# A change to a kernel

A Trainium2 kernel in raw Bass. Each change is traced through the code before it is run; then its result is given, and at the end why.

## The inputs

From the reference program:

~~~python
kernel_name = 'mk_xattn_ffn_d2_seqx_r4_1a2755'
~~~

The reference program's inputs, by name, type and shape:

~~~text
x: float32 [4, 512, 256]
ctx_1024: float32 [4, 64, 256]
mask_BxS2_bf1: bool [4, 64]
L0_xattn_Wq: float32 [256, 256]
L0_xattn_Wkv: float32 [256, 512]
L0_xattn_Wout: float32 [256, 256]
L0_ffn_rW1: float32 [128, 256]
L0_ffn_rb1: float32 [128]
L0_ffn_ln_g: float32 [128]
L0_ffn_ln_b: float32 [128]
L0_ffn_rW2: float32 [8, 128]
L0_ffn_rb2: float32 [8]
L0_ffn_qW: float32 [8, 256, 256]
L0_ffn_qb: float32 [8, 256]
L0_ffn_kW: float32 [8, 256, 256]
L0_ffn_kb: float32 [8, 256]
L0_ffn_vW: float32 [8, 256, 256]
L0_ffn_vb: float32 [8, 256]
L0_ffn_oW: float32 [8, 256, 256]
L0_ffn_ob: float32 [8, 256]
L1_xattn_Wq: float32 [256, 256]
L1_xattn_Wk: float32 [256, 256]
L1_xattn_Wv: float32 [256, 256]
L1_xattn_Wo: float32 [256, 256]
L1_xattn_pre_g: float32 [256]
L1_xattn_pre_b: float32 [256]
L1_xattn_ln_g: float32 [256]
L1_xattn_ln_b: float32 [256]
L1_ffn_k0: bool [512, 1024]
L1_ffn_k1: bool [1024, 1024]
L1_ffn_k2: bool [1024, 256]
L1_ffn_s0: float32 []
L1_ffn_s1: float32 []
L1_ffn_s2: float32 []
~~~

## The kernel

This version passes the check below. Parts that the changes do not touch are left out, as marked.

~~~python
from contextlib import ExitStack
import numpy as np
import concourse.bass as bass
# ... lines 4 to 9 stand in the diff
ACT = mybir.ActivationFunctionType
AX = mybir.AxisListType
P = 128
B, S, D = 4, 512, 256
T = B * S // P
TB = S // P
KC = D // P
S2 = 64
NCTX = B * S2
H0, H1 = 16, 8
E, HE, DH = 8, 16, 16
R1 = D // 2
FF = 1024
OC = FF // P
EPS = 1e-5
LOWEST = -3.4028234663852886e38
HC = HE // KC
G4 = 4
RING = 8
Q_PARTS, K_PARTS = (0, 0, 0, 1, 1, 2), (0, 1, 2, 0, 1, 0)
SPLIT_ROWS = len(Q_PARTS) * DH
MAX_ROWS = SPLIT_ROWS + 2
def bcast(ap, axis, n):
    ap = ap.unsqueeze(axis)
    shape = list(ap.shape)
    shape[axis] = n
    return ap.broadcast_to(shape)
def by(ap, n):
    dims = " ".join("abcdef"[:len(ap.shape) - 1])
    return ap.rearrange(f"{dims} (g n) -> {dims} g n", n=n)
class Steps:
    def __init__(self, engine, semaphore):
        self.engine, self.semaphore, self.count = engine, semaphore, 0
    def did(self, instruction):
        instruction.then_inc(self.semaphore, 1)
        self.count += 1
    def wait(self):
        self.engine.wait_ge(self.semaphore, self.count)
CONST_WIDTHS = (("ident", P), ("heads16", H0 // KC), ("heads8", H1 // KC), ("first", E), ("eps", 1), ("one", 1))
CONST = {name: slice(sum(w for _, w in CONST_WIDTHS[:i]), sum(w for _, w in CONST_WIDTHS[:i + 1]))
         for i, (name, _) in enumerate(CONST_WIDTHS)}
NCONST = sum(w for _, w in CONST_WIDTHS)
class Scope:
    def __init__(self, nc, name, stack):
        self.nc, self.name, self.stack = nc, name, stack
    def sem(self, name):
        return self.stack.enter_context(self.nc.semaphore(f"{self.name}_{name}"))
    def sems(self, names):
        return [self.sem(n) for n in names.split()]
    def sb(self, name, shape, dt=F32):
        return self.stack.enter_context(self.nc.sbuf_tensor(f"{self.name}_{name}", shape, dt))
def x_moments(nc, t, steps, b, done=None):
    for k in range(b * TB, (b + 1) * TB):
        steps.did(nc.vector.bn_stats(t.stats[:, k, :], t.x[:, k, :]))
    steps.wait()
    for k in range(b * TB, (b + 1) * TB):
        last = nc.vector.bn_aggr(t.x_mv[:, k, :], t.stats[:, k, :])
    if done:
        last.then_inc(done, 1)
def normalise(nc, t, b, out, src, mv):
    for i in range(TB):
        k = b * TB + i
        last = nc.vector.tensor_scalar(out[:, k, :], src[:, k, :], mv[:, k, 0:1], t.rstd[:, k:k + 1],
                                       ALU.subtract, ALU.mult)
    return last
def prepare_stage(nc, t, io, name, more, x_in, ahead, affine, rounds):
    with ExitStack() as stack:
        sc = Scope(nc, name, stack)
        loaded, own, c_var, c_std, c_normed, c_turned, c_taken = sc.sems(
            "loaded own c_var c_std c_normed c_turned c_taken")
        var_ready, std_ready, xn_ready, turned = sc.sems("var_ready std_ready xn_ready turned")
        xn = sc.sb("xn", [P, T, D])
# ... lines 82 to 90 left out
        def _(sp):
            for out, src in loads:
                sp.dma_start(out[:], src).then_inc(loaded, 16)
            for b, semaphore in enumerate(x_in or ()):
                sp.dma_start(t.x[:, b * TB:(b + 1) * TB, :], io["x"][:, b * TB:(b + 1) * TB, :]).then_inc(semaphore, 16)
            for out, src, semaphore in ahead:
                sp.dma_start(out[:], src).then_inc(semaphore, 16)
        @block.vector
        def _(dve):
            steps = Steps(dve, own)
            def normalised(j, src, mv):
                b = j % B
                dve.wait_ge(std_ready, j + 1)
                steps.did(nc.vector.reciprocal(t.rstd[:, b * TB:(b + 1) * TB], t.std[:, b * TB:(b + 1) * TB]))
                steps.wait()
                normalise(nc, t, b, xn, src, mv).then_inc(xn_ready, 1)
# ... lines 107 to 112 left out
            steps.did(nc.vector.tensor_scalar(t.bound[:], mask[:], 0.5, -LOWEST, ALU.subtract, ALU.mult))
# ... lines 114 to 118 left out
            for b in range(B):
# ... lines 120 to 122 left out
                else:
                    dve.wait_ge(xn_ready, b + 1)
                    for k in range(b * TB, (b + 1) * TB):
                        steps.did(nc.vector.bn_stats(t.stats[:, k, :], xn[:, k, :]))
# ... lines 127 to 130 left out
                if b == 0:
# ... lines 132 to 134 left out
                    for i in range(NCTX // P):
                        last = nc.vector.tensor_scalar(cn[:, i, :], cx[:, i, :], c_mv[:, i, 0:1], c_dev[:, 1, i:i + 1],
                                                       ALU.subtract, ALU.mult)
                    last.then_inc(c_normed, 1)
            for b in range(B):
                if rounds == 2:
                    normalised(B + b, xn, t.mv)
# ... lines 142 to 144 left out
        def _(act):
            def root(b, mv):
                nc.scalar.activation(t.std[:, b * TB:(b + 1) * TB], mv[:, b * TB:(b + 1) * TB, 1], ACT.Sqrt,
                                     bias=t.eps).then_inc(std_ready, 1)
# ... lines 149 to 153 left out
            for b in range(B):
                act.wait_ge(var_ready, b + 1)
                if rounds == 2:
                    act.wait_ge(xn_ready, b + 1)
                root(b, t.mv if rounds == 2 else t.x_mv)
            for c in range(KC):
                act.wait_ge(c_turned, c + 1)
                src = t.ps[:, c, 0:NCTX]
                nc.scalar.copy(t.ctxT[:, c, :], src)
                for a in range(2):
                    last = nc.scalar.copy(t.ctxT2[:, c, :, a, :], src.rearrange("p (b k) -> p b k", b=B))
# ... lines 165 to 169 left out
            for b in range(B):
                for c in range(KC):
                    act.wait_ge(turned, b * KC + c + 1)
                    out, bank = t.xnT[:, c, b * S:(b + 1) * S], t.ps[:, (b * KC + c + 4) % 8, :]
                    if affine is None:
                        nc.scalar.copy(out, bank)
# ... lines 176 to 179 left out
        def _(pe):
            pe.wait_ge(loaded, 16 * len(loads))
            for n, src in enumerate((cx, cn)):
                if n:
                    pe.wait_ge(c_normed, 1)
                for c in range(KC):
                    for i in range(NCTX // P):
                        last = nc.tensor.transpose(t.ps[:, n * KC + c, i * P:(i + 1) * P], src[:, i, c * P:(c + 1) * P],
                                                   t.ident)
                    last.then_inc(c_turned, 1)
            for b in range(B):
                pe.wait_ge(xn_ready, (rounds - 1) * B + b + 1)
                if b == 2:
                    pe.wait_ge(c_taken, 2 * KC)
                for c in range(KC):
                    for i in range(TB):
                        last = nc.tensor.transpose(t.ps[:, (b * KC + c + 4) % 8, i * P:(i + 1) * P],
                                                   xn[:, b * TB + i, c * P:(c + 1) * P], t.ident)
                    last.then_inc(turned, 1)
def layernorm_stage(nc, t, name, load):
    with ExitStack() as stack:
        sc = Scope(nc, name, stack)
        std_ready, xn_ready, turned, inverse = sc.sems("std_ready xn_ready turned inverse")
        xn = sc.sb("xn", [P, T, D])
# ... lines 204 to 208 left out
        def _(dve):
            dve.wait_ge(std_ready, 1)
            nc.vector.reciprocal(t.rstd[:], t.std[:]).then_inc(inverse, 1)
            dve.wait_ge(inverse, 1)
            for b in range(B):
                normalise(nc, t, b, xn, t.x, t.x_mv).then_inc(xn_ready, 1)
        @block.scalar
        def _(act):
            nc.scalar.activation(t.std[:], t.x_mv[:, :, 1], ACT.Sqrt, bias=t.eps).then_inc(std_ready, 1)
            for b in range(B):
                for c in range(KC):
                    act.wait_ge(turned, b * KC + c + 1)
                    nc.scalar.copy(t.xnT[:, c, b * S:(b + 1) * S], t.ps[:, b * KC + c, :])
        @block.tensor
        def _(pe):
            for b in range(B):
                pe.wait_ge(xn_ready, b + 1)
                for c in range(KC):
                    for i in range(TB):
                        last = nc.tensor.transpose(t.ps[:, b * KC + c, i * P:(i + 1) * P],
                                                   xn[:, b * TB + i, c * P:(c + 1) * P], t.ident)
                    last.then_inc(turned, 1)
def context_attention(nc, t, io, name, heads, W, W_in, order, scale, rotary, keys_in, limit, gelu, beside=None):
# ... lines 232 to 235 left out
    with ExitStack() as outer:
        so = Scope(nc, name, outer)
        w = {n: W[:, :, j, :] for j, n in enumerate(order)}
        qT = so.sb("qT", [P, KC, B * S])
# ... lines 240 to 243 left out
        with ExitStack() as stack:
            sc = Scope(nc, f"{name}_qkv", stack)
            v_ready, v_taken, made, taken, zeroed, k_sum, raw_ready, exchanged = sc.sems(
                "v_ready v_taken made taken zeroed k_sum raw_ready exchanged")
            if rotary:
                raw = sc.sb("raw", [P, 2, S])
                part = sc.sb("part", [P, 2, 2, S])
            jobs = [("k", None, c) for c in range(KC)] + [("q", b, c) for b in range(B) for c in range(KC)]
            def width(job):
                return NCTX if job[0] == "k" else S
            def target(job):
                kind, b, c = job
                return kT[:, c, :] if kind == "k" else qT[:, c, b * S:(b + 1) * S]
            block = stack.enter_context(nc.Block())
            @block.tensor
            def _(pe):
# ... lines 260 to 266 left out
                for j in range(len(jobs) + rotary):
                    if j < len(jobs):
# ... lines 269 to 271 left out
                        src = keys_in if kind == "k" else t.xnT
                        for kc in range(KC):
                            rhs = src[:, kc, :] if kind == "k" else src[:, kc, b * S:(b + 1) * S]
                            last = nc.tensor.matmul(t.ps[:, 2 * (j % 4), 0:width(jobs[j])],
                                                    w[kind][:, kc, c * P:(c + 1) * P], rhs, start=kc == 0, stop=kc == KC - 1)
                        last.then_inc(made, 1)
# ... lines 278 to 284 left out
            def _(dve):
# ... lines 286 to 289 left out
                for b in range(B):
                    dve.wait_ge(v_ready, b + 1)
                    for half in range(2):
                        r = slice(half * 64, half * 64 + 64)
                        last = nc.vector.tensor_copy(vd[r, b, :, half, 0:dh],
                                                     by(by(t.ps[r, b, 0:D], 2 * dh), dh)[:, :, half, :])
                    last.then_inc(v_taken, 1)
                if rotary:
                    dve.wait_ge(W_in, 32)
                    for j, job in enumerate(jobs):
# ... lines 300 to 303 left out
                        for a in range(2):
                            if a:
                                dve.wait_ge(exchanged, j + 1)
                            src, table = (raw[:, j % 2, 0:n], t.ps[:, 2 * (j % 4) + 1, 0:n])[a], t.rot[a]
                            out = part[:, j % 2, a, 0:n]
                            if job[0] == "k":
                                src, out, table = by(src, S2), by(out, S2), bcast(table[:, 0:S2], 1, B)
                            last = nc.vector.tensor_tensor(out, src, table, ALU.mult)
# ... lines 312 to 319 left out
            if rotary:
                @block.gpsimd
                def _(pool):
                    for j, job in enumerate(jobs):
                        pool.wait_ge(taken, j + 1)
                        n = width(job)
                        nc.gpsimd.tensor_tensor(target(job), part[:, j % 2, 0, 0:n], part[:, j % 2, 1, 0:n], ALU.add)\
                            .then_inc(k_sum, 1)
            @block.scalar
            def _(act):
                for j, job in enumerate(jobs):
                    act.wait_ge(made, j + 1)
# ... lines 332 to 335 left out
                    nc.scalar.copy(out, t.ps[:, 2 * (j % 4), 0:n]).then_inc(done, 1)
        TURN, LAG, DEEP = 2, 3, 4
        with ExitStack() as stack:
            sc = Scope(nc, f"{name}_attend", stack)
            scores_ready, bounded, max_ready, centred, exp_ready, p_turned, p_evacuated, o_ready, o_taken, \
                rsum_ready, stats_ready = sc.sems("scores_ready bounded max_ready centred exp_ready p_turned p_evacuated o_ready o_taken "
# ... lines 342 to 379 left out
            def _(dve):
                for i in range(T + LAG + gelu):
                    if i < T:
# ... lines 383 to 387 left out
                        if limit is None:
                            b = i // TB
                            for c in range(KC):
                                ins = nc.vector.tensor_tensor(by(out[:, c, :], S2), by(banks[:, c, :], S2),
# ... lines 392 to 396 left out
                        nc.vector.tensor_reduce(mx[:, i % DEEP, :], by(prob[:, i % DEEP, :], S2), AX.X, ALU.max)\
                            .then_inc(max_ready, 1)
                    if LAG <= i < T + LAG:
                        j = i - LAG
                        dve.wait_ge(o_ready, j + 1)
                        sums = by(t.ps[:, 6 + j % 2, 0:heads * (dh + 1)], dh + 1)
# ... lines 403 to 406 left out
                        nc.vector.tensor_tensor(by(o[:, j, :], dh), sums[:, :, 0:dh], bcast(rsum[:, j % 2, :], 2, dh),
# ... lines 408 to 418 left out
            def _(pool):
                for i in range(T):
                    pool.wait_ge(max_ready, i + 1)
                    pr = by(prob[:, i % DEEP, :], S2)
                    nc.gpsimd.tensor_tensor(pr, pr, bcast(mx[:, i % DEEP, :], 2, S2), ALU.subtract).then_inc(centred, 1)
            @block.scalar
            def _(act):
                for i in range(T + TURN):
                    if i >= TURN:
# ... lines 428 to 432 left out
                        nc.scalar.copy(probT[:, j % 2, :].rearrange("p (a n) -> p a n", a=n), t.ps[:, 4:4 + n, :])\
# ... lines 434 to 439 left out
def project_stage(nc, t, io, name, o, w_out):
    with ExitStack() as stack:
        sc = Scope(nc, name, stack)
        own, turned, evacuated, y_ready, y_added = sc.sems("own turned evacuated y_ready y_added")
# ... lines 444 to 446 left out
        def _(pe):
            for i in range(T + 1):
                if i < T:
# ... lines 450 to 453 left out
                    last.then_inc(turned, 1)
                if i:
                    j = i - 1
                    pe.wait_ge(evacuated, j + 1)
                    if j >= 2:
                        pe.wait_ge(y_added, j - 1)
# ... lines 460 to 462 left out
                    last.then_inc(y_ready, 1)
        @block.scalar
        def _(act):
            for i in range(T):
                act.wait_ge(turned, i + 1)
                if i >= 2:
                    act.wait_ge(y_ready, i - 1)
                nc.scalar.copy(oT[:, i % 2, :], t.ps[:, i % 2, 0:KC * P]).then_inc(evacuated, 1)
        @block.vector
        def _(dve):
            steps = Steps(dve, own)
            for j in range(T):
                dve.wait_ge(y_ready, j + 1)
                nc.vector.tensor_tensor(t.x[:, j, :], t.x[:, j, :], t.ps[:, 2 + j % 2, 0:D], ALU.add).then_inc(y_added, 1)
                if j % TB == TB - 1:
                    dve.wait_ge(y_added, j + 1)
                    x_moments(nc, t, steps, j // TB)
def gelu_stage(nc, t, io, name, o, w_out):
    HELD = 6
    with ExitStack() as stack:
        sc = Scope(nc, name, stack)
        cols_in, own, std_ready, inverse, normed, turned, evacuated, returned, v_added, y_ready, gelu_ready, \
            x_added = sc.sems("cols_in own std_ready inverse normed turned evacuated returned v_added y_ready gelu_ready x_added")
# ... lines 486 to 493 left out
        def _(pe):
            for i in range(T + 1):
                if i < T:
# ... lines 497 to 501 left out
                    last.then_inc(turned, 1)
                if i:
# ... lines 504 to 515 left out
                    last.then_inc(y_ready, 1)
        @block.scalar
        def _(act):
            nc.scalar.activation(t.std[:], t.mv[:, :, 1], ACT.Sqrt, bias=t.eps).then_inc(std_ready, 1)
            act.wait_ge(cols_in, 16)
            for i in range(T + 1):
                if i < T:
                    act.wait_ge(turned, i + 1)
                    if i >= 2:
                        act.wait_ge(y_ready, i - 1)
# ... lines 526 to 529 left out
                if i:
                    j = i - 1
                    act.wait_ge(y_ready, j + 1)
# ... lines 533 to 542 left out
        def _(dve):
            steps = Steps(dve, own)
            dve.wait_ge(std_ready, 1)
            nc.vector.reciprocal(t.rstd[:], t.std[:]).then_inc(inverse, 1)
            dve.wait_ge(inverse, 1)
            for b in range(B):
                normalise(nc, t, b, o, o, t.mv).then_inc(normed, 1)
# ... lines 550 to 560 left out
def round_steps(n):
    now, before, after, later = (0 <= m < PAIRS for m in (n, n - 1, n + 1, n + 2))
    at = {}
    def put(on, slot, place, *step):
        if on:
            at.setdefault((slot, place), []).append(step)
    for g in range(HE // G4):
        last = g == HE // G4 - 1
# ... lines 569 to 586 left out
    if n == -2:
        for b, slot in enumerate((1, 3, 4, 7)):
            put(True, slot, 0, "route_hidden", None, b)
        put(True, 9, 0, "route_norm", None, None)
    if n == -1:
        for b, slot in enumerate((0, 1, 2, 3)):
# ... lines 593 to 600 left out
    steps = []
# ... lines 602 to 613 left out
MISC_AT = {step: i for i, step in enumerate(MISC_LIST)}
ROUTE_LIST = [s for n in (-2, -1) for s in round_steps(n)
              if s[0] in ("route_hidden", "route_turn", "route_logits", "route_gates", "route_bias")]
ROUTE_AT = {(kind, a): i for i, (kind, _, a) in enumerate(ROUTE_LIST)}
# ... lines 618 to 641 left out
        for kind, m, arg in round_steps(self.n):
# ... lines 643 to 663 left out
class ExpertWeights:
    def __init__(self, sc, io):
        self.buffers = [sc.sb(n, [P, w]) for n, w in (("wqk", QW), ("wv", VW), ("wo", KC * D))]
        self.semaphores = sc.sems("wqk_in wv_in wo_in")
        self.sources = [io[n] for n in ("e_qk", "e_v", "e_o")]
    def load_first(self, sp):
        for buffer, src, semaphore in zip(self.buffers, self.sources, self.semaphores):
            sp.dma_start(buffer[:], src[0]).then_inc(semaphore, 16)
def expert_stage(nc, t, io, weights):
    with ExitStack() as stack:
        sc = Scope(nc, "experts", stack)
        wqk_in, wv_in, wo_in = weights.semaphores
        qk_moved, max_moved = sc.sems("qk_moved0 qk_moved1"), sc.sems("max_moved0 max_moved1")
        max_scores, maxed, scores, exped, summed, out_taken = sc.sems("max_scores maxed scores exped summed out_taken")
        misc_made, added, high_ready, rest_ready, mid_ready, low_ready, max_high, max_split, inverse, normed, \
            gate_ready, k_ones, v_ones, v_taken, turned_taken, sum_clear, own = sc.sems(
                "misc_made added high_ready rest_ready mid_ready low_ready max_high max_split inverse normed "
                "gate_ready k_ones v_ones v_taken turned_taken sum_clear own")
        wqk, wv, wo = weights.buffers
        qs = [sc.sb(f"qs{i}", [MAX_ROWS, HE, S], BF16) for i in range(2)]
        ks = [sc.sb(f"ks{i}", [MAX_ROWS, HE, S], BF16) for i in range(2)]
        parts = sc.sb("parts", [P, 4, 3, S], BF16)
        rest = sc.sb("rest", [P, 2, S])
        vs = [sc.sb(f"vs{i}", [P, TB, HE, DH + 1]) for i in range(2)]
        prob = sc.sb("prob", [P, RING, TB, S])
        out_sb = sc.sb("out_sb", [P, S])
        rinv = sc.sb("rinv", [P, TB, G4])
        on = sc.sb("on", [P, TB, D])
        onT = sc.sb("onT", [P, KC, S])
        nmx = sc.sb("nmx", [P, TB, HE])
        nm = sc.sb("nm", [HC, 2, S], BF16)
        gate = sc.sb("gate", [P, TB])
        ROUTE_HEAD = RING - 4
        assert T * R1 == TB * S and T * P == TB * S
# ... lines 698 to 704 left out
        r_w1, r_lg, r_pr, r_cand = by(r_w1, R1), by(r_lg, E), by(r_pr, E), by(r_cand, E)
        r_pick = r_pick.rearrange("p (a k e) -> p a k e", a=2, e=E)
        r_loads = ((r_w1, io["rW1"]), (r_rows, io["r_rows"]), (r_cols, io["r_cols"]), (r_ob[0:E, :], io["ob"]))
        r_loaded, r_made, r_hidden, r_var, r_std, r_normed, r_relu, r_logits, r_centred, r_exp, r_gates, r_turned, r_bias \
            = sc.sems("r_loaded r_made r_hidden r_var r_std r_normed r_relu r_logits r_centred r_exp r_gates r_turned r_bias")
# ... lines 710 to 730 left out
        def _(sp):
# ... lines 732 to 737 left out
            def move_split(r, m, c):
                r.wait(low_ready, project_count, m, 2 * c + 1)
                for a, (dst, order) in enumerate(((qs[m % 2], Q_PARTS), (ks[m % 2], K_PARTS))):
                    for g, part in enumerate(order):
                        sp.dma_start(dst[g * DH:(g + 1) * DH, c * HC:(c + 1) * HC, :], parts[:, 2 * c + a, part, :])\
# ... lines 743 to 765 left out
            for out, src in r_loads:
                sp.dma_start(out, src).then_inc(r_loaded, 16)
            Rounds(sp, nc, {"start": start, "row_max": step, "project": projected, "end": end})
        @block.tensor
        def _(pe):
# ... lines 771 to 780 left out
            def route_hidden(r, _, b):
# ... lines 782 to 784 left out
                for i in range(TB):
                    k = b * TB + i
                    for kc in range(KC):
                        last = nc.tensor.matmul(route_bank("route_hidden", b)[:, i * R1:(i + 1) * R1],
                                                t.xnT[:, kc, k * P:(k + 1) * P], r_w1[:, kc, :],
# ... lines 790 to 874 left out
            def project(r, m, a):
# ... lines 876 to 879 left out
                for kc in range(KC):
                    col = ((w * KC + c) * KC + kc) * P
                    last = nc.tensor.matmul(SH, wqk[:, col:col + P], t.xnT[:, kc, (m % B) * S:(m % B + 1) * S],
                                            start=kc == 0, stop=kc == KC - 1)
                last.then_inc(misc_made, 1)
            def project_v(r, m, half):
# ... lines 886 to 888 left out
                for i in range(2):
                    tok = (m % B) * S + (2 * half + i) * P
                    for kc in range(KC):
                        last = nc.tensor.matmul(SH[:, i * D:(i + 1) * D], t.xnT[:, kc, tok:tok + P],
# ... lines 893 to 911 left out
        def _(act):
# ... lines 913 to 917 left out
            def route_turn(r, _, b):
                act.wait_ge(r_made, ROUTE_AT["route_turn", b] + 1)
                nc.scalar.activation(r_hT[:, b * S:(b + 1) * S], route_bank("route_turn", b), ACT.Relu,
# ... lines 921 to 925 left out
            def route_gates(r, _, b):
                act.wait_ge(r_made, ROUTE_AT["route_gates", b] + 1)
                nc.scalar.copy(r_gT[:, b * S:(b + 1) * S], route_bank("route_gates", b)[0:E, :]).then_inc(r_turned, 1)
# ... lines 929 to 938 left out
            def project(r, m, a):
# ... lines 940 to 944 left out
                nc.scalar.activation(parts[:, a, 0, :], SH, ACT.Identity, bias=bias).then_inc(high_ready, 1)
            def values(r, m, a):
# ... lines 947 to 953 left out
                nc.scalar.copy(out_sb[:], OUT).then_inc(out_taken, 1)
            def turn_norm(r, m, c):
                r.wait(misc_made, misc_count, m, "turn_norm", c)
                nc.scalar.copy(onT[:, c, :], SH).then_inc(turned_taken, 1)
# ... lines 958 to 961 left out
        def _(dve):
# ... lines 963 to 967 left out
            def project(r, m, a):
# ... lines 969 to 974 left out
                nc.vector.scalar_tensor_tensor(rest[:, a % 2, :], SH, bias, parts[:, a, 0, :], ALU.add, ALU.subtract)\
                    .then_inc(rest_ready, 1)
            def project_v(r, m, half):
# ... lines 978 to 980 left out
                for i in range(2):
                    last = nc.vector.tensor_tensor(vs[m % 2][:, 2 * half + i, :, 0:DH], by(SH[:, i * D:(i + 1) * D], DH),
                                                   by(wv[:, KC * D:VW], DH), ALU.add)
                last.then_inc(v_taken, 1)
            def row_max(r, m, c):
# ... lines 986 to 988 left out
                elif m >= 1:
# ... lines 990 to 994 left out
                nc.vector.tensor_tensor(nm[:, 1, :], SH[0:HC, :], nm[:, 0, :], ALU.subtract).then_inc(max_split, 1)
            def turn_out(r, m, g):
# ... lines 997 to 1000 left out
                for q in range(TB):
                    last = nc.vector.tensor_tensor(by(on[:, q, g * G4 * DH:(g + 1) * G4 * DH], DH), heads[:, q, :, 0:DH],
# ... lines 1003 to 1023 left out
            def route_hidden(r, _, b):
                ks = range(b * TB, (b + 1) * TB)
                dve.wait_ge(r_made, ROUTE_AT["route_hidden", b] + 1)
                nc.vector.tensor_tensor(r_h[:, b * TB:(b + 1) * TB, :], by(route_bank("route_hidden", b), R1),
# ... lines 1028 to 1035 left out
            def route_norm(r, _, a):
                dve.wait_ge(r_std, B)
                step(nc.vector.reciprocal(t.rstd[:], t.std[:]))
                for k in range(T):
                    last = nc.vector.tensor_scalar(r_h[:, k, :], r_h[:, k, :], t.mv[:, k, 0:1], t.rstd[:, k:k + 1],
                                                   ALU.subtract, ALU.mult)
                    if k % TB == TB - 1:
                        last.then_inc(r_normed, 1)
            def largest(n):
                step(nc.vector.tensor_reduce(r_one, r_lg, AX.X, ALU.max))
                step(nc.vector.tensor_tensor(r_cand, r_lg, bcast(r_one, 2, E), ALU.is_equal))
                step(nc.vector.tensor_tensor(r_cand, r_cand, bcast(t.const[:, CONST["first"]], 1, T), ALU.mult))
                step(nc.vector.tensor_reduce(r_one, r_cand, AX.X, ALU.max))
                step(nc.vector.tensor_tensor(r_pick[:, n, :, :], r_cand, bcast(r_one, 2, E), ALU.is_equal))
            def route_pick(r, _, i):
                if i == 0:
                    dve.wait_ge(r_made, ROUTE_AT["route_logits", None] + 1)
                    nc.vector.tensor_tensor(r_lg, by(route_bank("route_logits", None)[:, 0:T * E], E),
                                            bcast(r_rows[:, R1:R1 + E], 1, T), ALU.add).then_inc(r_logits, 1)
                    dve.wait_ge(r_logits, 1)
                    step(nc.vector.tensor_reduce(r_one, r_lg, AX.X, ALU.max))
                    nc.vector.tensor_tensor(r_lg, r_lg, bcast(r_one, 2, E), ALU.subtract).then_inc(r_centred, 1)
                if i == 1:
                    dve.wait_ge(r_exp, 1)
                    step(nc.vector.tensor_reduce(r_one, r_pr, AX.X, ALU.add))
                    step(nc.vector.reciprocal(r_one, r_one))
                    step(nc.vector.tensor_tensor(r_pr, r_pr, bcast(r_one, 2, E), ALU.mult))
                if i == 2:
                    step(nc.vector.tensor_copy(r_lg, r_pr))
                    largest(0)
                if i == 3:
                    step(nc.vector.tensor_scalar(r_cand, r_pick[:, 0, :, :], -2.0, None, ALU.mult))
                    step(nc.vector.tensor_tensor(r_lg, r_lg, r_cand, ALU.add))
                if i == 4:
                    largest(1)
                if i == 5:
                    step(nc.vector.tensor_tensor(r_cand, r_pick[:, 0, :, :], r_pick[:, 1, :, :], ALU.add))
                    step(nc.vector.tensor_tensor(r_pr, r_pr, r_cand, ALU.mult))
                    step(nc.vector.tensor_reduce(r_one, r_pr, AX.X, ALU.add))
                    step(nc.vector.reciprocal(r_one, r_one))
                    nc.vector.tensor_tensor(t.gates[:].rearrange("p e k -> p k e"), r_pr, bcast(r_one, 2, E), ALU.mult)\
                        .then_inc(r_gates, 1)
            def route_bias(r, _, j):
                dve.wait_ge(r_made, ROUTE_AT["route_bias", j] + 1)
                xs = t.x[:, 2 * j:2 * j + 2, :]
                nc.vector.tensor_tensor(xs, xs, by(route_bank("route_bias", j), D), ALU.add).then_inc(r_bias, 1)
            steps = Steps(dve, own)
            nc.vector.memset(OUT, 0.0).then_inc(sum_clear, 1)
            for i in range(2):
                nc.vector.memset(vs[i][:, :, :, DH:DH + 1], 1.0).then_inc(v_ones, 1)
            Rounds(dve, nc, {"maxima": maxima, "project": project, "project_v": project_v, "row_max": row_max,
                             "turn_out": turn_out, "add": add, "route_hidden": route_hidden, "route_norm": route_norm,
                             "route_pick": route_pick, "route_bias": route_bias})
        @block.gpsimd
        def _(pool):
            def project(r, m, a):
                r.wait(rest_ready, project_count, m, a)
                if m >= 1:
                    r.wait(qk_moved[a // 2], moved_count, m - 1)
                nc.gpsimd.tensor_tensor(parts[:, a, 1, :], rest[:, a % 2, :], t.one.broadcast_to([P, S]), ALU.mult)\
                    .then_inc(mid_ready, 1)
                r.wait(mid_ready, project_count, m, a)
                if m >= 2 and a % 2:
                    r.wait(scores, score_count, m - 2, HC * (a // 2 + 1) - 1, TB - 1)
                nc.gpsimd.tensor_tensor(parts[:, a, 2, :], rest[:, a % 2, :], parts[:, a, 1, :], ALU.subtract)\
                    .then_inc(low_ready, 1)
                if a == 3 and m < 2 and r.expert is None:
                    pool.wait_ge(low_ready, project_count(m, a))
                    nc.gpsimd.memset(ks[m][SPLIT_ROWS:MAX_ROWS, :, :], 1.0).then_inc(k_ones, 1)
                    pool.wait_ge(k_ones, m + 1)
            Rounds(pool, nc, {"project": project})
EARLY = 2
def sign_steps():
# ... lines 1109 to 1128 stand in the diff
    steps = sign_steps()
    units = [s for s in steps if s[0] in ("layer0", "layer1")]
    unit = {s: i for i, s in enumerate(units)}
    early = [("layer1", 0, c) for c in range(EARLY)]
    turns = [s for s in units if s not in early]
    bank = {s: t.ps[:, i % 4, :] for i, s in enumerate(turns)} | {s: t.ps[:, 4 + i, :] for i, s in enumerate(early)}
# ... lines 1135 to 1153 stand in the diff
                sp.wait_ge(y_added, (b + 1) * TB)
                sp.dma_start(io["out"][:, b * TB:(b + 1) * TB, :], t.x[:, b * TB:(b + 1) * TB, :]).then_inc(stored, 16)
            sp.wait_ge(stored, 16 * B)
        @block.tensor
# ... lines 1158 to 1166 stand in the diff
                for c in range(EARLY):
# ... lines 1168 to 1174 stand in the diff
                    pe.wait_ge(kept, unit[had_before[this]] + 1)
                for k in range(OC - 1 if this in early else 0, n):
                    if kind == "layer1" and c == 0:
                        pe.wait_ge(low, unit["layer0", b, k] + 1)
                    last = add_chunk(bank[this], w, src, k, n, c)
                last.then_inc(made, 1)
            def output(b, i):
                j = b * TB + i
                if j < EARLY:
                    pe.wait_ge(kept, unit["layer1", 0, j] + 1)
                if j >= 2:
                    pe.wait_ge(y_added, j - 1)
# ... lines 1187 to 1211 stand in the diff
            def root(b):
# ... lines 1213 to 1222 stand in the diff
                if kind == "turn":
                    x_part(b)
                if kind not in ("layer0", "layer1"):
                    continue
# ... lines 1227 to 1242 stand in the diff
            def normalise(b):
                dve.wait_ge(std_ready, b + 1)
                own_steps.did(nc.vector.reciprocal(t.rstd[:, b * TB:(b + 1) * TB], t.std[:, b * TB:(b + 1) * TB]))
                if b >= 2:
                    dve.wait_ge(turned, b - 1)
                own_steps.wait()
                for i in range(TB):
                    k = b * TB + i
                    last = nc.vector.tensor_scalar(xn[:, b % 2, i, :], t.x[:, k, :], t.x_mv[:, k, 0:1], t.rstd[:, k:k + 1],
                                                   ALU.subtract, ALU.mult)
# ... lines 1253 to 1266 stand in the diff
                    normalise(b)
                elif kind == "turn":
                    x_part(b)
                elif kind == "output":
                    j = b * TB + a
                    dve.wait_ge(y_ready, j + 1)
# ... lines 1273 to 1287 stand in the diff
    with ExitStack() as stack:
        sc = Scope(nc, "main", stack)
        t = State()
        t.ps = stack.enter_context(nc.psum_tensor("ps", [P, 8, 512], F32))
        t.const = sc.sb("const", [P, NCONST])
        t.x = sc.sb("x", [P, T, D])
        t.xnT = sc.sb("xnT", [P, KC, B * S])
        t.gates = sc.sb("gates", [P, E, T])
        t.stats = sc.sb("stats", [P, T, 6])
        t.mv = sc.sb("mv", [P, T, 2])
        t.x_mv = sc.sb("x_mv", [P, T, 2])
        t.std = sc.sb("std", [P, T])
        t.rstd = sc.sb("rstd", [P, T])
        t.ident = t.const[:, CONST["ident"]]
        t.eps = t.const[:, CONST["eps"]]
        t.one = t.const[:, CONST["one"]]
        t.heads = {16: t.const[:, CONST["heads16"]], 8: t.const[:, CONST["heads8"]]}
        def context_buffers(si):
            t.ctxT = si.sb("ctxT", [P, KC, NCTX])
            t.ctxT2 = si.sb("ctxT2", [P, KC, B, 2, S2])
            t.ctxnT = si.sb("ctxnT", [P, KC, NCTX])
            t.bound = si.sb("bound", [P, NCTX])
            t.pre = si.sb("pre", [P, 2, KC])
        with ExitStack() as inner:
            si = Scope(nc, "first", inner)
            context_buffers(si)
            rot = si.sb("rot", [P, 2 * S + P])
            t.rot, t.exchange = [rot[:, 0:S], rot[:, S:2 * S]], rot[:, 2 * S:]
            order = ("q", "k", "v", "o")
            W, W_in = si.sb("w", [P, KC, len(order), D]), si.sem("w_in")
            prepare_stage(nc, t, io, "prepare0", [(t.const, io["const"])], si.sems("x_in0 x_in1 x_in2 x_in3"),
                          [(rot, io["rot"], W_in), (W, io["a0"], W_in)], None, 1)
            context_attention(nc, t, io, "attn0", H0, W, W_in, order, (D // H0) ** -0.5, True, t.ctxT, None, False)
        with ExitStack() as inner:
# ... lines 1322 to 1330 stand in the diff
        with ExitStack() as inner:
            si = Scope(nc, "second", inner)
            context_buffers(si)
            order = ("q", "k", "v", "o")
            W, W_in, signs_in = si.sb("w", [P, KC, len(order), D]), si.sem("w_in"), si.sem("signs_in")
            words = [si.sb(f"words{i}", [P, rows, width // 4], U32)
                     for i, (rows, width) in enumerate(((2 * KC, FF), (OC, FF), (OC, D)))]
            def make_signs(dve):
                signs = [w[:].bitcast(U8) for w in words]
                dve.wait_ge(signs_in, 16 * 4)
                nc.vector.tensor_tensor(t.w0[:], signs[0][:, 0:KC, :], signs[0][:, KC:2 * KC, :], ALU.subtract)
                nc.vector.tensor_scalar(t.w1[:], signs[1], 2.0, -1.0, ALU.mult, ALU.add).then_inc(t.signs_ready, 1)
                nc.vector.tensor_scalar(t.w2[:], signs[2], 2.0, -1.0, ALU.mult, ALU.add).then_inc(t.signs_ready, 1)
                nc.vector.tensor_scalar(t.sv4[:, 0:1], t.sv[:, 0:1], 4.0, None, ALU.mult)
                nc.vector.tensor_scalar(t.sv4[:, 1:2], t.sv[:, 1:2], 2.0, None, ALU.mult).then_inc(t.signs_ready, 1)
            prepare_stage(nc, t, io, "prepare1", [], None, [(W, io["a1"], W_in)] + [
                (out, io[n], signs_in) for out, n in zip(words + [t.sv], ("k0", "k1", "k2", "sv"))],
                          (t.pre[:, 0, :], t.pre[:, 1, :]), 2)
            context_attention(nc, t, io, "attn1", H1, W, W_in, order, D ** -0.5, False, t.ctxnT, 1e4 * D ** 0.5,
                              True, make_signs)
        sign_stage(nc, t, io)
def constants():
    const = np.zeros((P, NCONST), np.float32)
    rows = np.arange(P)
    const[:, CONST["ident"]] = np.eye(P)
    dh = D // H0
    for heads in (H0, H1):
        const[:, CONST[f"heads{heads}"]] = rows[:, None] // (D // heads) == np.arange(heads // KC)[None]
    const[:, CONST["first"]] = np.arange(E, 0, -1)
    const[:, CONST["eps"]] = EPS
    const[:, CONST["one"]] = 1
    div = np.exp(np.arange(0, dh, 2, dtype=np.float32) * np.float32(-np.log(10000.0) / dh))
    angle = (np.arange(S, dtype=np.float32)[:, None] * div).T
    which = rows % dh
    sign = np.where(which < dh // 2, -1, 1).astype(np.float32)[:, None]
    exchange = np.eye(P)[(rows // dh) * dh + (rows + dh // 2) % dh]
    rot = np.concatenate([np.cos(angle)[which % (dh // 2)], np.sin(angle)[which % (dh // 2)] * sign, exchange], 1)
    return const, rot.astype(np.float32)
def lay_out(i):
    f = lambda name: np.asarray(i[name])
    chunks = lambda w: w.reshape(w.shape[0] // P, P, -1).transpose(1, 0, 2)
    rep = lambda row: np.broadcast_to(row, (P,) + row.shape)
    cols = lambda v: v.reshape(-1, P).T
    a = {}
    a["const"], a["rot"] = constants()
    a["x"] = f("x").reshape(T, P, D).transpose(1, 0, 2)
    a["ctx"] = f("ctx_1024").reshape(NCTX // P, P, D).transpose(1, 0, 2)
    a["mask"] = rep(f("mask_BxS2_bf1").view(np.uint8).reshape(NCTX))
    a["pre"] = np.stack([cols(f("L1_xattn_pre_g")), cols(f("L1_xattn_pre_b"))], 1)
    wq, wkv, wo = f("L0_xattn_Wq"), f("L0_xattn_Wkv"), f("L0_xattn_Wout")
    a["a0"] = np.stack([chunks(w) for w in (wq, wkv[:, :D], wkv[:, D:], wo)], 2)
    a["a1"] = np.stack([chunks(f(f"L1_xattn_W{n}")) for n in "qkvo"], 2)
    a["a1_cols"] = np.stack([cols(f("L1_xattn_ln_g")), cols(f("L1_xattn_ln_b"))], 1)
    a["rW1"] = chunks(f("L0_ffn_rW1").T)
    a["r_rows"] = np.concatenate([rep(f("L0_ffn_rb1")), rep(f("L0_ffn_rb2"))], 1)
    a["r_cols"] = np.concatenate([f("L0_ffn_ln_g")[:, None], f("L0_ffn_ln_b")[:, None], f("L0_ffn_rW2").T], 1)
    a["ob"] = f("L0_ffn_ob")
    order = np.arange(D).reshape(KC, HC, DH).transpose(0, 2, 1).reshape(KC, P)
    qk, biases = [], []
    for n in "qk":
        w = f(f"L0_ffn_{n}W").transpose(0, 2, 1)
        w = w.reshape(E, KC, P, D)[:, :, :, order]
        qk.append(w.transpose(0, 2, 3, 1, 4).reshape(E, P, -1))
        biases.append(f(f"L0_ffn_{n}b")[:, order].transpose(0, 2, 1))
    a["e_qk"] = np.concatenate(qk + biases, 2)
# ... lines 1396 to 1402 left out
def kernel(**inputs):
# ... lines 1404 to 1413 left out
    return np.ascontiguousarray(out.transpose(1, 0, 2)).reshape(B, S, D)
~~~

## The check

Each version is built for the chip and then run in the instruction-level simulator with its race detector on. The run must end, and the outputs must be finite and agree with the reference within bounds. A version can fail by a data race, a semaphore race, a deadlock, NaN or inf, wrong values, a read of memory that it has not written, or a refusal by the build. The simulator fills memory that was never written with NaN and refuses most reads of bytes that still belong to an earlier tile.

## Change 1, to the kernel above

~~~diff
--- before.py
+++ after.py
@@ -4,6 +4,7 @@
 from concourse import mybir
 F32 = mybir.dt.float32
 BF16 = mybir.dt.bfloat16
+F32R = mybir.dt.float32r
 U8 = mybir.dt.uint8
 U32 = mybir.dt.uint32
 ALU = mybir.AluOpType
@@ -1109,20 +1110,18 @@
     steps = [("normalise", 0, None), ("turn", 0, None), ("normalise", 1, None)]
     for c in range(OC):
         steps.append(("layer0", 0, c))
-        if c == 0:
-            steps.append(("turn", 1, None))
         if c >= 2:
             steps.append(("early", 0, c - 2))
-    steps += [("early", 0, OC - 2)] + [("layer1", 0, c) for c in range(EARLY)]
+    steps += [("turn", 1, None), ("early", 0, OC - 2)] + [("layer1", 0, c) for c in range(EARLY)]
     for b in range(B):
         for c in range(OC):
+            if b and c == 0:
+                steps += [("output", b - 1, i) for i in range(TB)]
             if b or c >= EARLY:
                 steps.append(("layer1", b, c))
             if b + 1 < B:
                 steps.append(("layer0", b + 1, c))
-            if b and c < TB:
-                steps.append(("output", b - 1, c))
-            if b + 2 < B and c in (1, OC // 2):
+            if b + 2 < B and c in (1, OC - 1):
                 steps.append(("normalise" if c == 1 else "turn", b + 2, None))
     return steps + [("output", B - 1, i) for i in range(TB)]
 def sign_stage(nc, t, io):
@@ -1135,19 +1134,18 @@
     had_before = {s: turns[i - 4] for i, s in enumerate(turns) if i >= 4}
     with ExitStack() as stack:
         sc = Scope(nc, "sign", stack)
-        x_high, x_rest, x_mid, x_low = sc.sems("x_high x_rest x_mid x_low")
-        std_ready, own, xn_ready, turned = sc.sems("std_ready own xn_ready turned")
-        made, kept, high, left, mid, low, y_ready, y_added, stored = sc.sems(
-            "made kept high left mid low y_ready y_added stored")
-        xn = sc.sb("xn", [P, 2, TB, D])
-        xp = sc.sb("xp", [P, 2, 3, KC, S], BF16)
-        xr = sc.sb("xr", [P, KC, S])
-        hp = [[sc.sb(f"hp{layer}_{i}", [P, 3, OC, S], BF16) for i in range(2)] for layer in range(2)]
-        hf = sc.sb("hf", [P, 2, S])
-        hr = sc.sb("hr", [P, 2, S])
+        x_high, x_low, std_ready, own, xn_ready, turned = sc.sems("x_high x_low std_ready own xn_ready turned")
+        made, kept, high, low, y_ready, y_added, stored = sc.sems("made kept high low y_ready y_added stored")
+        xp = sc.sb("xp", [P, 2, KC, S], F32R)
+        hp = [[sc.sb(f"hp{layer}_{i}", [P, 2, OC, S], F32R) for i in range(n)] for layer, n in enumerate((2, 1))]
+        free = t.xnT[:].rearrange("p c n -> p (c n)")
+        xn = free[:, 0:2 * TB * D].rearrange("p (a i n) -> p a i n", a=2, n=D)
+        hf = by(free[:, 2 * TB * D:2 * TB * D + 2 * S], S)
         block = stack.enter_context(nc.Block())
         def layer_of(kind):
             return 0 if kind == "layer0" else 1
+        def parts_of(kind, b):
+            return hp[0][b % 2] if kind == "layer0" else hp[1][0]
         @block.sync
         def _(sp):
             for b in range(B):
@@ -1158,9 +1156,9 @@
         def _(pe):
             pe.wait_ge(t.signs_ready, 3)
             def add_chunk(target, w, src, k, n, c):
-                for part in range(3):
+                for part in range(2):
                     last = nc.tensor.matmul(target, w[:, k, c * P:(c + 1) * P], src[:, part, k, :],
-                                            start=k == 0 and part == 0, stop=k == n - 1 and part == 2)
+                                            start=k == 0 and part == 0, stop=k == n - 1 and part == 1)
                 return last
             def sum_early(k):
                 pe.wait_ge(low, unit["layer0", 0, k] + 1)
@@ -1168,7 +1166,7 @@
                     add_chunk(bank["layer1", 0, c], t.w1, hp[0][0], k, OC, c)
             def products(kind, b, c):
                 this = kind, b, c
-                w, src, n = (t.w0, xp[:, b % 2, :, :, :], KC) if kind == "layer0" else (t.w1, hp[0][b % 2], OC)
+                w, src, n = (t.w0, xp, KC) if kind == "layer0" else (t.w1, hp[0][b % 2], OC)
                 if kind == "layer0":
                     pe.wait_ge(x_low, b + 1)
                 if this in had_before:
@@ -1187,25 +1185,27 @@
                 for k in range(OC):
                     if i == 0:
                         pe.wait_ge(low, unit["layer1", b, k] + 1)
-                    for part in range(3):
-                        last = nc.tensor.matmul(t.ps[:, 4 + j % 2, 0:D], hp[1][b % 2][:, part, k, i * P:(i + 1) * P],
-                                                t.w2[:, k, :], start=k == 0 and part == 0, stop=k == OC - 1 and part == 2)
+                    for part in range(2):
+                        last = nc.tensor.matmul(t.ps[:, 4 + j % 2, 0:D], hp[1][0][:, part, k, i * P:(i + 1) * P],
+                                                t.w2[:, k, :], start=k == 0 and part == 0, stop=k == OC - 1 and part == 1)
                 last.then_inc(y_ready, 1)
             for kind, b, a in steps:
                 if kind == "turn":
                     pe.wait_ge(xn_ready, b + 1)
                     if b:
-                        pe.wait_ge(x_rest, b)
+                        pe.wait_ge(x_low, b)
                     for c in range(KC):
                         for i in range(TB):
                             last = nc.tensor.transpose(t.ps[:, 6 + c, i * P:(i + 1) * P],
                                                        xn[:, b % 2, i, c * P:(c + 1) * P], t.ident)
                     last.then_inc(turned, 1)
                 elif kind == "output":
+                    if a == 0 and b + 1 < B:
+                        products("layer1", b + 1, 0)
                     output(b, a)
                 elif kind == "early":
                     sum_early(a)
-                elif kind != "normalise":
+                elif kind == "layer0" or kind == "layer1" and (b == 0 or a > 0):
                     products(kind, b, a)
         @block.scalar
         def _(act):
@@ -1213,10 +1213,10 @@
                 nc.scalar.activation(t.std[:, b * TB:(b + 1) * TB], t.x_mv[:, b * TB:(b + 1) * TB, 1], ACT.Sqrt,
                                      bias=t.eps).then_inc(std_ready, 1)
             def x_part(b):
-                if b >= 2:
-                    act.wait_ge(made, unit["layer0", b - 2, OC - 1] + 1)
+                if b:
+                    act.wait_ge(made, unit["layer0", b - 1, OC - 1] + 1)
                 act.wait_ge(turned, b + 1)
-                nc.scalar.copy(xp[:, b % 2, 0, :, :], t.ps[:, 6:6 + KC, :]).then_inc(x_high, 1)
+                nc.scalar.copy(xp[:, 0, :, :], t.ps[:, 6:6 + KC, :]).then_inc(x_high, 1)
             for b in range(B):
                 root(b)
             for kind, b, c in steps:
@@ -1227,16 +1227,16 @@
                 u, layer = unit[kind, b, c], layer_of(kind)
                 act.wait_ge(made, u + 1)
                 if u >= 2:
-                    act.wait_ge(left, u - 1)
+                    act.wait_ge(low, u - 1)
                 nc.scalar.activation(hf[:, u % 2, :], bank[kind, b, c], ACT.Relu, scale=t.sv4[:, layer:layer + 1])\
                     .then_inc(kept, 1)
                 act.wait_ge(kept, u + 1)
-                if c == 0 and b >= 2:
-                    if layer == 0:
+                if c == 0:
+                    if layer == 0 and b >= 2:
                         act.wait_ge(made, unit["layer1", b - 2, OC - 1] + 1)
-                    else:
-                        act.wait_ge(y_ready, (b - 1) * TB)
-                nc.scalar.copy(hp[layer][b % 2][:, 0, c, :], hf[:, u % 2, :]).then_inc(high, 1)
+                    if layer == 1 and b >= 1:
+                        act.wait_ge(y_ready, b * TB)
+                nc.scalar.copy(parts_of(kind, b)[:, 0, c, :], hf[:, u % 2, :]).then_inc(high, 1)
         @block.vector
         def _(dve):
             own_steps = Steps(dve, own)
@@ -1253,14 +1253,7 @@
                 last.then_inc(xn_ready, 1)
             def x_part(b):
                 dve.wait_ge(x_high, b + 1)
-                if b:
-                    dve.wait_ge(x_low, b)
-                nc.vector.tensor_tensor(xr[:], t.ps[:, 6:6 + KC, :], xp[:, b % 2, 0, :, :], ALU.subtract)\
-                    .then_inc(x_rest, 1)
-                dve.wait_ge(x_rest, b + 1)
-                nc.vector.tensor_copy(xp[:, b % 2, 1, :, :], xr[:]).then_inc(x_mid, 1)
-                dve.wait_ge(x_mid, b + 1)
-                nc.vector.tensor_tensor(xp[:, b % 2, 2, :, :], xr[:], xp[:, b % 2, 1, :, :], ALU.subtract)\
+                nc.vector.tensor_tensor(xp[:, 1, :, :], t.ps[:, 6:6 + KC, :], xp[:, 0, :, :].bitcast(F32), ALU.subtract)\
                     .then_inc(x_low, 1)
             for kind, b, a in steps:
                 if kind == "normalise":
@@ -1273,15 +1266,10 @@
                     nc.vector.scalar_tensor_tensor(t.x[:, j, :], t.ps[:, 4 + j % 2, 0:D], t.sv[:, 2:3], t.x[:, j, :],
                                                    ALU.mult, ALU.add).then_inc(y_added, 1)
                 elif kind != "early":
-                    u, parts = unit[kind, b, a], hp[layer_of(kind)][b % 2]
+                    u, parts = unit[kind, b, a], parts_of(kind, b)
                     dve.wait_ge(high, u + 1)
-                    nc.vector.tensor_tensor(hr[:, u % 2, :], hf[:, u % 2, :], parts[:, 0, a, :], ALU.subtract)\
-                        .then_inc(left, 1)
-                    dve.wait_ge(left, u + 1)
-                    nc.vector.tensor_copy(parts[:, 1, a, :], hr[:, u % 2, :]).then_inc(mid, 1)
-                    dve.wait_ge(mid, u + 1)
-                    nc.vector.tensor_tensor(parts[:, 2, a, :], hr[:, u % 2, :], parts[:, 1, a, :], ALU.subtract)\
-                        .then_inc(low, 1)
+                    nc.vector.tensor_tensor(parts[:, 1, a, :], hf[:, u % 2, :], parts[:, 0, a, :].bitcast(F32),
+                                            ALU.subtract).then_inc(low, 1)
 class State:
     pass
 def build(nc, io):
@@ -1322,9 +1310,9 @@
             weights = ExpertWeights(Scope(nc, "expert_weights", inner), io)
             layernorm_stage(nc, t, "ln1", weights.load_first)
             expert_stage(nc, t, io, weights)
-        t.w0 = sc.sb("w0", [P, KC, FF], BF16)
-        t.w1 = sc.sb("w1", [P, OC, FF], BF16)
-        t.w2 = sc.sb("w2", [P, OC, D], BF16)
+        t.w0 = sc.sb("w0", [P, KC, FF], F32R)
+        t.w1 = sc.sb("w1", [P, OC, FF], F32R)
+        t.w2 = sc.sb("w2", [P, OC, D], F32R)
         t.sv = sc.sb("sv", [P, 3])
         t.sv4 = sc.sb("sv4", [P, 3])
         t.signs_ready = sc.sem("signs_ready")
~~~

### Trace

1. The diff, hunk by hunk.
 - `F32R` is defined.
 - `sign_steps`: `turn 1` moves behind all `layer0, 0`. Outputs of b-1 come in one group before `layer1, b, 0`. Turns b+2 move from c = 4 to c = 7.
 - Buffers: `xp` becomes one [2, KC, S] F32R buffer. `hp` becomes two buffers for layer 0 and one for layer 1, in two parts. `xn` and `hf` become views of `t.xnT`. `xr`, `hr` and the semaphores `x_rest`, `x_mid`, `left`, `mid` go.
 - PE: two parts per product. Turns wait on `x_low`. `layer1, b+1, 0` is issued before the outputs of b.
 - ACT: changed waits before writing `xp`, `hf`, `hp`.
 - DVE: one subtraction replaces three instructions, for x and for each unit.
 - `w0`, `w1`, `w2` become F32R.

2. Step order.
 - Prologue: normalise 0, turn 0, normalise 1, layer0(0,0..7) with early 0..5 between, then turn 1, early 6, layer1(0,0), layer1(0,1).
 - The early sums cover k = 0..6. `range(OC - 1 if this in early else 0, n)` adds k = 7, so the sum is complete.
 - Iteration b=0: layer0(1,0), layer0(1,1), normalise 2, then layer1(0,2), layer0(1,2) and so on to layer1(0,7), layer0(1,7), turn 2.
 - Iteration 1 begins with outputs 0..3, layer1(1,0), layer0(2,0). Iteration 3 has outputs of b=2 and no layer0. The last four outputs follow.

3. Does PE's own reordering break the count of `made`? At `output, b-1, 0`, PE runs `products("layer1", b, 0)`. The later step is skipped by `kind == "layer1" and (b == 0 or a > 0)`. Outputs are not units and increment `y_ready`, so no other unit crosses layer1(b,0). `made` still rises in unit order. For b=3 outputs, `b + 1 < B` is false, and each product is issued once.

4. Single `xp`. ACT writes part 0 for b=1 after `act.wait_ge(made, unit["layer0", b - 1, OC - 1] + 1)`, that is made >= 8, so all layer0(0,*) reads are complete. The step order puts layer0(0,7) before turn 1, and layer0(1,7) before turn 2, so the wait can be met.
 DVE reads part 0 and writes part 1 after `x_high >= b+1`, which carries the same order. ACT's next overwrite of part 0 is behind DVE's subtraction, because PE passed `pe.wait_ge(x_low, b)` before turn b and ACT waits for `turned >= b+1`. Products of layer0(b) wait `x_low >= b+1`. Closed.

5. PSUM banks 6 and 7. PE rewrites them at turn b after `x_low >= b`, the last reader being DVE's subtraction. ACT's read precedes it through `x_high`. No two engines meet in a bank there.

6. `xn` and `hf` in `t.xnT`. One partition holds KC*B*S = 4096 elements. `xn` uses 0..2047 and `hf` 2048..3071, so the views fit and do not overlap. `by(free[...], S)` gives [P, 2, 512], and the four-dim view has i = 4.
 Does anything in the stage still read `t.xnT`? PE reads `xp`, `hp`, the weights, `xn` and `t.ident`; the earlier readers belong to blocks of earlier stages that have ended. Normalise b>=2 waits `turned >= b-1`, so turn b-2 has read its half.

7. `hf`. ACT writes slot u%2 after `act.wait_ge(low, u - 1)`, so DVE has finished unit u-2. That subtraction had waited for `high >= u-1`, so ACT's copy of u-2 is finished too. The copy itself waits `kept >= u+1`. Both removed waits on `left` and `mid` guarded `hr` and the mid part, which no longer exist.

8. `hp[0]`. Unit layer0(2,0) writes buffer 0 after `made` of layer1(0,7), which comes eight steps or more earlier. PE had waited for every `low` of layer0(0,*) by way of the early sums and k=7, so DVE's accesses are ordered too. For b=3, layer1(1,0) waits each k, and layer1(1,7) is complete before the overwrite.

9. `hp[1][0]` has one buffer. ACT at layer1(b,0), b>=1, waits `y_ready >= b*TB`: 4 at b=1, 12 at b=3. These are all outputs of b-1, whose first waits on `low` of all eight chunks. Units c>0 follow on ACT, and DVE's low write follows `high`. No read of the old batch remains.

10. Does that wait close a cycle? Take b=1. PE, after turn 2, issues layer1(1,0). It needs `low` of layer0(1,0..7) and `kept` of the unit four turns back; both are earlier in ACT's and DVE's lists. PE then issues outputs 0..3. These need `low` of layer1(0,*), `kept` of layer1(0,0) and (0,1), and `y_added` of j-2.
 DVE, having done x_part(2), runs output j on `y_ready >= j+1` and needs no ACT instruction of layer1(1,0). ACT empties the bank, waits y_ready >= 4, then writes high. PE meets layer0(2,0) only afterwards. No cycle; b=2 and b=3 are the same shape.

11. Turns and cycles. DVE's x_part(2) waits `x_high >= 3`; ACT needs made of layer0(1,7) and turned 3; PE needs xn_ready 3 (normalise 2, DVE step far earlier) and x_low 2. Normalise 2 needs turned >= 1. All are behind in the lists. Banks 4 and 5: output j<2 waits for `kept` of the early sums, and later ones wait for `y_added`.

12. Operand legality. Both matmul operands are now F32R in all three products, with moving widths 512, 512 and 256 and stationary width 128. Every F32R buffer is written by ACT or DVE with an F32R output: `w0` by tensor_tensor, `w1` and `w2` by tensor_scalar, the parts by copy and subtraction. The subtraction reads part 0 as `bitcast(F32)`, same size. PSUM outputs stay fp32. The Trainium skill does not state how an F32R write rounds.

13. Values. The weights are -1, 0 or 1 and exact. If the F32R write rounds, high plus low restores nearly the whole fp32 value, since low takes the rounded high back off `hf`. If it did not round, low would be zero and the precision that of one pass, a remaining uncertainty. The scales in `sv4` are untouched.

14. Space. Weights grow from 24 to 48 KiB. In the sign stage, 128 KiB falls to `xp` 8 plus `hp` 96 = 104 KiB. With about 35 KiB of main buffers that is about 187 KiB, under 208. The attention scope also carries 24 KiB more: its base is about 83 KiB, and the visible context, weight and word buffers add about 31 KiB. Some attention buffers are left out, but the visible ones (`qT` 16 KiB, tiles of o and prob) leave ample room. The expert stage is allocated before the weights and does not change.

15. Weighing. The riskiest new access is ACT's write into the single `hp[1][0]`, closed by `act.wait_ge(y_ready, b * TB)` together with the outputs grouped ahead. The single `xp` is closed by the `made` wait and the moved turns. What remains is F32R rounding and the builder's treatment of it. The forecast is a pass.

Verdict before the run: it passes the check (chance of passing: 84 in 100).

### Result

The version passed the check. It also gave the right result on a Trainium2 chip.

## Why change 1 passed

A near version deadlocked:

~~~text
DeadlockException: Deadlock detected!
simulate(): machine quiescent with 50 timeline(s) still parked — deadlock:
  core 0 I-14179: parked on SemWait { wait: SyncWait { sync_type: semaphore, id: 243, ant_name: Some("sign_y_added"), wait_mode: sem_ge_imm, wait_value: Some(4), wait_reg: None }, receive_overhead_ns: 0 }
  core 0 I-14521: parked on SemWait { wait: SyncWait { sync_type: semaphore, id: 243, ant_name: Some("sign_y_added"), wait_mode: sem_ge_imm, wait_value: Some(1), wait_reg: None }, receive_overhead_ns: 29 }
~~~

From that version to this one:

~~~diff
--- before.py
+++ after.py
@@ -1116,8 +1116,8 @@
     for b in range(B):
         for c in range(OC):
+            if b and c == 0:
+                steps += [("output", b - 1, i) for i in range(TB)]
             if b or c >= EARLY:
                 steps.append(("layer1", b, c))
-            if b and c == 0:
-                steps += [("output", b - 1, i) for i in range(TB)]
             if b + 1 < B:
                 steps.append(("layer0", b + 1, c))
@@ -1201,8 +1201,10 @@
                     last.then_inc(turned, 1)
                 elif kind == "output":
+                    if a == 0 and b + 1 < B:
+                        products("layer1", b + 1, 0)
                     output(b, a)
                 elif kind == "early":
                     sum_early(a)
-                elif kind != "normalise":
+                elif kind == "layer0" or kind == "layer1" and (b == 0 or a > 0):
                     products(kind, b, a)
         @block.scalar
~~~

The place most likely to break is the single layer-1 buffer `hp[1][0]`. At `layer1, b, 0`, ACT waits with `act.wait_ge(y_ready, b * TB)` before it copies part 0 and increments `high`. PE can reach that count only if DVE performs outputs, because `pe.wait_ge(y_added, j - 1)` holds each output with j >= 2.

The line that keeps this right is `steps += [("output", b - 1, i) for i in range(TB)]`, placed ahead of `layer1, b, 0`. DVE then adds the outputs before `dve.wait_ge(high, u + 1)`.

The near version lists `layer1, b, 0` first. At b = 1, DVE waits for `high`, ACT waits for `y_ready` >= 4, and PE has issued outputs 0 and 1 only. For output 2 it waits for `y_added` >= 1. The message shows this wait with value 1 (I-14521, likely PE), and one with value 4 (I-14179, likely the sync engine's `sp.wait_ge(y_added, (b + 1) * TB)` at b = 0). The ACT and DVE waits are not among the two printed.

The rule comes from the code: each engine meets its waits in the order of its own step list, so that order must not close a cycle.

The trace in hindsight. The forecast was right. Step 10 decided it: it found that DVE reaches the outputs without any ACT instruction of `layer1(1,0)`, and the near version's deadlock is what follows when that is untrue. Step 9 set out the wait that makes the order matter. Step 13's "The weights are -1, 0 or 1" rests partly on left-out input layout for `w0`, and its rounding argument was a guess. Step 14's "ample room" for attention rests on left-out buffers. The result settles that the build accepts the space and operands and that the values agree in the simulator and on the chip; it does not show how an F32R write rounds.

To carry over. When a double buffer becomes single and its writer waits for all the old batch's readers, trace the step list of every engine. The engine that frees those readers must come to that work before it waits for the new write.
